# A change to a kernel

A Trainium2 kernel in raw Bass. Each change is traced through the code before it is run; then its result is given, and at the end why.

## The inputs

From the reference program:

~~~python
kernel_name = 'mk_cond_resid_d1_seqx_r2_4bcdfd'
_drawn_inputs = setup_inputs
def setup_inputs(seed: int=0):
    np.random.seed(seed)
    _w = jnp.asarray
    def _rec_inputs():
        import jax
        import jax.numpy as jnp
        _rk = jax.random.key(seed)
        x = 4.136e-05 + 0.9999 * jax.random.normal(jax.random.fold_in(_rk, 1), (32, 512, 512), jnp.float32)
        _lenS = 512 - jax.random.randint(jax.random.fold_in(_rk, 7), (32,), 0, max(1, 512 // 4) + 1, jnp.int32)
        _lenS2 = 512 - jax.random.randint(jax.random.fold_in(_rk, 8), (32,), 0, max(1, 512 // 4) + 1, jnp.int32)
        cond_1024 = -0.00608245 + 1.00131 * jax.random.normal(jax.random.fold_in(_rk, 11), (32, 512), jnp.float32)
        return (x, cond_1024)
    x, cond_1024 = _rec_inputs()
    def _L0_cond_setup():
        import jax, jax.numpy as jnp
        import numpy as np
        B, T, D_IN, V_IN, E = (64, 128, 512, 512, 512)
        key = jax.random.key(seed)
        ks = jax.random.split(key, 16)
        s = 0.01
        return {'video': jax.random.normal(ks[0], (B, V_IN), jnp.float32), 'seq': jax.random.normal(ks[1], (B, T, D_IN), jnp.float32), 'W_z': jax.random.normal(ks[2], (D_IN, E), jnp.float32) * s, 'U_z': jax.random.normal(ks[3], (E, E), jnp.float32) * s, 'C_z': jax.random.normal(ks[4], (V_IN, E), jnp.float32) * s, 'b_z': jnp.zeros((E,), jnp.float32), 'W_r': jax.random.normal(ks[5], (D_IN, E), jnp.float32) * s, 'U_r': jax.random.normal(ks[6], (E, E), jnp.float32) * s, 'C_r': jax.random.normal(ks[7], (V_IN, E), jnp.float32) * s, 'b_r': jnp.zeros((E,), jnp.float32), 'W': jax.random.normal(ks[8], (D_IN, E), jnp.float32) * s, 'U': jax.random.normal(ks[9], (E, E), jnp.float32) * s, 'C': jax.random.normal(ks[10], (V_IN, E), jnp.float32) * s, 'b': jnp.zeros((E,), jnp.float32)}
    _L0_cond_all = _L0_cond_setup()
    _L0_cond_in = {k: v for k, v in _L0_cond_all.items() if k in ('W_z', 'U_z', 'C_z', 'b_z', 'W_r', 'U_r', 'C_r', 'b_r', 'W', 'U', 'C', 'b')}
    del _L0_cond_all
    return {'x': x, 'cond_1024': cond_1024, 'L0_cond_W_z': _L0_cond_in['W_z'], 'L0_cond_U_z': _L0_cond_in['U_z'], 'L0_cond_C_z': _L0_cond_in['C_z'], 'L0_cond_b_z': _L0_cond_in['b_z'], 'L0_cond_W_r': _L0_cond_in['W_r'], 'L0_cond_U_r': _L0_cond_in['U_r'], 'L0_cond_C_r': _L0_cond_in['C_r'], 'L0_cond_b_r': _L0_cond_in['b_r'], 'L0_cond_W': _L0_cond_in['W'], 'L0_cond_U': _L0_cond_in['U'], 'L0_cond_C': _L0_cond_in['C'], 'L0_cond_b': _L0_cond_in['b']}
def setup_inputs(seed=0):
    import zlib
    import numpy as np
    out = dict(_drawn_inputs(seed))
    spreads = {'L0_cond_b_z': (0.0, 0.8), 'L0_cond_b_r': (0.0, 0.8), 'L0_cond_b': (0.0, 0.1)}
    factors = {'L0_cond_W_z': 3.823,
     'L0_cond_U_z': 8.0,
     'L0_cond_C_z': 4.656,
     'L0_cond_W_r': 8.0,
     'L0_cond_U_r': 8.0,
     'L0_cond_C_r': 8.0}
    for name, (base, spread) in spreads.items():
        noise = np.random.default_rng([zlib.crc32(name.encode()), seed]).standard_normal(out[name].shape)
        drawn = base * np.exp(spread * noise) if base else spread * noise
        out[name] = jnp.asarray(drawn.astype(out[name].dtype))
    for name, factor in factors.items():
        out[name] = (out[name] * factor).astype(out[name].dtype)
    return out
~~~

## The kernel

This version passes the check below.

~~~python
import concourse.bass as bass
from concourse import mybir
from contextlib import ExitStack
def conditioned_gru_residual_kernel(nc, x, cond, W_z, U_z, C_z, b_z, W_r, U_r, C_r, b_r, W_h, U_h, C_h, b_h, out):
    f32, f16, bf16, i32 = mybir.dt.float32, mybir.dt.float16, mybir.dt.bfloat16, mybir.dt.int32
    ALU, ACT, AX = mybir.AluOpType, mybir.ActivationFunctionType, mybir.AxisListType
    B, T, D = x.shape
    E = U_z.shape[1]
    P = 128
    J = P // B
    Q = P // B
    N = E // J
    G = 3
    R, Z, C = 0, 1, 2
    BANK = 512
    SET = 4
    BLOCK = 8
    BODY = 8
    BUFS = 4
    OUTS = 2
    STEPS = BLOCK * BODY
    PASSES = T // STEPS
    SLOTS = 4
    HALVES = 2
    PARTS = ((0, 0), (0, 1), (1, 0))
    GROUPS = Q * len(PARTS)
    BEFORE_C = 3
    PE_SLOT, DVE_SLOT = 0, 8
    BY_QUEUE = {nc.sync.engine: (0, 2), nc.scalar.engine: (1, 3)}
    POW = 14
    LEAST = 2.0 ** -60
    SETS = T // SET
    TOTAL_STEP, POWER_STEP, DOWN_STEP = 0, 1, 2
    SUM_STEP, WHOLE_STEP, HIGH_STEP, TURN_AHEAD = 0, 1, 2, 3
    UZ, UR = G, G + 1
    SPLITS = (R, Z, C, UR, UZ)
    GATES = 2
    W_GATES, W_C, U_GATES = 0, 1, 2
    SCALES = ((R, Z), (C,), (UZ, UR))
    SCALE_OF = {g: k for k, group in enumerate(SCALES) for g in group}
    assert D == E and J * N == E and Q * B == N and T % STEPS == 0
    x_rows = x.rearrange("b (n t) (j e) -> n j b t e", t=BLOCK, j=J)
    out_rows = out.rearrange("b (n t) (j e) -> n j b t e", t=BLOCK, j=J)
    ctx = ExitStack()
    with ctx:
        def sb(name, shape, dt=f32):
            return ctx.enter_context(nc.sbuf_tensor(name, shape, dt))
        def sem(name):
            return ctx.enter_context(nc.semaphore(name))
        u = sb("u", [P, G, Q, E])
        w_stage = sb("w_stage", [P, G, Q, E])
        w = [sb(n, [P, G, Q, E], f16) for n in ("w_hi", "w_lo")]
        uz = [sb(n, [P, Q, E], f16) for n in ("uz_hi", "uz_lo")]
        ur = [sb(n, [P, Q, E], f16) for n in ("ur_hi", "ur_lo")]
        h_hi, h_lo = sb("h_hi", [P, N], f16), sb("h_lo", [P, N], f16)
        gates_up, gates_down, gates_minus = sb("gates_up", [P, 1]), sb("gates_down", [P, 1]), sb("gates_minus", [P, 1])
        c_w = sb("c_w", [P, G, Q, E])
        x_nat = [sb(f"x_nat{n}", [P, BLOCK, N]) for n in range(BUFS)]
        result = [sb(f"result{n}", [P, BLOCK, N]) for n in range(OUTS)]
        x_abs = sb("x_abs", [P, SET * N], bf16)
        x_sum = sb("x_sum", [P, 3])
        x_pow, x_up, x_down = ([sb(f"{n}{k}", [P, c]) for k in range(2)] for n, c in (("x_pow", 1), ("x_up", 1), ("x_down", 2)))
        x_whole = [sb(f"x_whole{k}", [P, SET * N]) for k in range(2)]
        table = sb("table", [P, 1])
        x_parts = [sb(f"x_parts{k}", [P, SET * N, 2], f16) for k in range(2)]
        x_t = sb("x_t", [P, SET, N, 2], f16)
        row_sum, all_sum = sb("row_sum", [P, B]), sb("all_sum", [P, B])
        w_top = sb("w_top", [P, len(SPLITS)])
        w_pow, w_up, w_down = (sb(n, [P, len(SCALES)]) for n in ("w_pow", "w_up", "w_down"))
        state = sb("state", [P, SLOTS, N])
        h_t = sb("h_t", [P, N])
        reset = sb("reset", [P, N])
        reset_t = sb("reset_t", [P, N])
        gate_r, gate_z, gate_c = sb("gate_r", [P, N]), sb("gate_z", [P, N]), sb("gate_c", [P, N])
        keep, kept, taken = sb("keep", [P, N]), sb("kept", [P, N]), sb("taken", [P, N])
        cond_nat = sb("cond_nat", [P, N])
        cond_t = sb("cond_t", [P, N])
        bias = sb("bias", [P, G, N])
        base = sb("base", [P, G, N])
        zeros = sb("zeros", [P, BANK], f16)
        banks = [ctx.enter_context(nc.psum_tensor(f"banks{k}", [P, GATES, BANK], f32)) for k in range(2)]
        c_bank = ctx.enter_context(nc.psum_tensor("c_bank", [P, HALVES, BANK], f32))
        p_bank = [ctx.enter_context(nc.psum_tensor(f"p_bank{k}", [P, BANK], f32)) for k in range(2)]
        def cell(k, g):
            return banks[k][:, g, 0:N]
        s_state_zero, s_zeros = sem("s_state_zero"), sem("s_zeros")
        s_cond_in, s_bias_in = sem("s_cond_in"), sem("s_bias_in")
        s_c_in, s_w_in, s_u_in = ([sem(f"{n}{g}") for g in range(G)] for n in ("s_c_in", "s_w_in", "s_u_in"))
        s_cond_t, s_base_mm, s_base, s_bits = sem("s_cond_t"), sem("s_base_mm"), sem("s_base"), sem("s_bits")
        x_in = [sem(f"x_in{n}") for n in range(BUFS)]
        result_out = [sem(f"result_out{n}") for n in range(OUTS)]
        s_row_sum, s_all_sum = sem("s_row_sum"), sem("s_all_sum")
        s_w_top, s_w_total, s_w_link, s_w_up, s_w_hi, s_w_lo = (
            sem(n) for n in ("s_w_top", "s_w_total", "s_w_link", "s_w_up", "s_w_hi", "s_w_lo"))
        h_hi_ready, h_lo_ready, s_gates_scale = sem("h_hi_ready"), sem("h_lo_ready"), sem("s_gates_scale")
        x_whole_ready, x_down_ready = sem("x_whole_ready"), sem("x_down_ready")
        x_summed, x_totaled, x_link, x_scaled = sem("x_summed"), sem("x_totaled"), sem("x_link"), sem("x_scaled")
        x_hi_ready, x_lo_ready, x_t_ready = sem("x_hi_ready"), sem("x_lo_ready"), sem("x_t_ready")
        seeded, c_seeded, projected = sem("seeded"), sem("c_seeded"), sem("projected")
        r_mm, z_mm, c_mm = sem("r_mm"), sem("z_mm"), sem("c_mm")
        r_gate, z_keep, z_gate, c_gate = sem("r_gate"), sem("z_keep"), sem("z_gate"), sem("c_gate")
        reset_ready, reset_t_ready = sem("reset_ready"), sem("reset_t_ready")
        kept_ready, taken_ready = sem("kept_ready"), sem("taken_ready")
        h_ready, h_t_ready, out_ready = sem("h_ready"), sem("h_t_ready"), sem("out_ready")
        def stage_of(g):
            return u[:, Z] if g == UZ else u[:, R] if g == UR else w_stage[:, g]
        def split_of(g, part_):
            return uz[part_][:] if g == UZ else ur[part_][:] if g == UR else w[part_][:, g]
        def half(a):
            return slice(N // HALVES * a, N // HALVES * (a + 1))
        def base_cell(g):
            return c_bank[:, 0, 0:N] if g == C else cell(1, g)
        def half_cols(j, a):
            return slice(N * j + N // HALVES * a, N * j + N // HALVES * (a + 1))
        def in_halves(tile):
            return tile.rearrange("p (a n) -> p a n", a=HALVES)
        def part(j):
            return slice(B * j, B * (j + 1))
        def cols(c):
            return slice(N * c, N * (c + 1))
        def load_weights(queue, tile, source, done):
            rows = source.rearrange("(j q s) e -> j s q e", j=J, q=Q)
            for p in BY_QUEUE[queue.engine]:
                queue.dma_start(tile[part(p)], rows[p]).then_inc(done, 16)
        block = ctx.enter_context(nc.Block())
        @block.sync
        def _(sp):
            def load_x(n, j):
                for p in range(J):
                    sp.dma_start(x_nat[j][part(p)], x_rows[n, p]).then_inc(x_in[j], 16)
            load_weights(sp, w_stage[:, R], W_r, s_w_in[R])
            load_weights(sp, w_stage[:, Z], W_z, s_w_in[Z])
            load_x(0, 0)
            load_weights(sp, w_stage[:, C], W_h, s_w_in[C])
            sp.dma_start(cond_nat[:], cond.rearrange("b (j e) -> j b e", j=J)).then_inc(s_cond_in, 16)
            load_weights(sp, u[:, Z], U_z, s_u_in[Z])
            load_weights(sp, u[:, R], U_r, s_u_in[R])
            for g, b in enumerate((b_r, b_z, b_h)):
                sp.dma_start(bias[:, g], b.rearrange("(j e) -> j e", j=J).unsqueeze(1).to_broadcast([J, B, N])).then_inc(s_bias_in, 16)
            for g, c in enumerate((C_r, C_z, C_h)):
                load_weights(sp, c_w[:, g], c, s_c_in[g])
            load_weights(sp, u[:, C], U_h, s_u_in[C])
            for n in range(1, BUFS):
                load_x(n, n)
            def block_of_steps(i, j, last):
                n = i * BODY + j
                if last and j == BODY - 1:
                    sp.wait_ge(out_ready, T - 1)
                    for p in range(J):
                        sp.dma_start(out_rows[n, p][:, 0:BLOCK - 1], result[j % OUTS][part(p), 0:BLOCK - 1])\
                            .then_inc(result_out[j % OUTS], 16)
                    sp.wait_ge(out_ready, T)
                    sp.dma_start(out_rows[n][:, :, BLOCK - 1], result[j % OUTS][:, BLOCK - 1]).then_inc(result_out[j % OUTS], 16)
                    return
                sp.wait_ge(out_ready, BLOCK * (n + 1) if last else sp.snap(BLOCK * n + BLOCK))
                if not (last and j >= BODY - BUFS):
                    load_x(n + BUFS, j % BUFS)
                for p in range(J):
                    sp.dma_start(out_rows[n, p], result[j % OUTS][part(p)]).then_inc(result_out[j % OUTS], 16)
            with nc.Fori(0, PASSES - 1, engines=[sp.engine], hint_back_edge=True) as i:
                for j in range(BODY):
                    block_of_steps(i, j, False)
            for j in range(BODY):
                block_of_steps(PASSES - 1, j, True)
            for n in range(OUTS):
                sp.wait_ge(result_out[n], 16 * J * (T // BLOCK // OUTS) + (16 if n == OUTS - 1 else 0))
        @block.gpsimd
        def _(pool):
            nc.gpsimd.memset(state[:], 0.0).then_inc(s_state_zero, 1)
            nc.gpsimd.memset(h_t[:], 0.0).then_inc(s_state_zero, 1)
            nc.gpsimd.memset(zeros[:], 0.0).then_inc(s_zeros, 1)
            nc.gpsimd.memset(all_sum[:], 1.0).then_inc(s_all_sum, 1)
            nc.gpsimd.memset(row_sum[:], 0.0).then_inc(s_row_sum, 1)
            for p in range(J):
                pool.wait_ge(s_row_sum, p + 1)
                nc.gpsimd.affine_select(out=row_sum[:], in_=row_sum[:], compare_op=ALU.not_equal, fill=1.0, base=-B * p,
                                        pattern=[[-1, B]], channel_multiplier=1).then_inc(s_row_sum, 1)
            pool.wait_ge(s_state_zero, 2)
            pool.sem_inc(h_t_ready, HALVES)
            def rest_of_x(k, part_of):
                return nc.gpsimd.tensor_tensor(x_parts[k][:, part_of, 1], x_whole[k][:, part_of], x_parts[k][:, part_of, 0],
                                               ALU.subtract)
            pool.wait_ge(x_hi_ready, 1)
            rest_of_x(0, slice(0, SET * N)).then_inc(x_lo_ready, SET)
            def step(i, tt, first, last):
                s = i * STEPS + tt
                j, t = divmod(tt, BLOCK)
                m, c = tt // SET + 1, tt % SET
                now = s + 1 if first or last else pool.snap(s + 1)
                pool.wait_ge(z_keep, now)
                nc.gpsimd.tensor_tensor(kept[:], keep[:], state[:, (tt - 1) % SLOTS], ALU.mult).then_inc(kept_ready, 1)
                if not (last and m == STEPS // SET):
                    if c == 0:
                        sets = i * (STEPS // SET) + (m + 1)
                        pool.wait_ge(x_hi_ready, sets if first or last else pool.snap(sets))
                    rest_of_x(m % 2, cols(c)).then_inc(x_lo_ready, 1)
                o = j % OUTS
                if t == 0 and (j >= OUTS or not first):
                    pool.wait_ge(result_out[o], 16 * J * (i * (BODY // OUTS) + j // OUTS))
                pool.wait_ge(h_ready, HALVES * (s + 1) if first or last else pool.snap(HALVES * s + HALVES))
                if not (last and tt == STEPS - 1):
                    pool.wait_ge(h_lo_ready, HALVES * (s + 2) if first or last else pool.snap(HALVES * s + 2 * HALVES))
                nc.gpsimd.tensor_tensor(result[o][:, t], x_nat[j % BUFS][:, t], state[:, tt % SLOTS], ALU.add)\
                    .then_inc(out_ready, 1)
            for tt in range(STEPS):
                step(0, tt, True, False)
            with nc.Fori(1, PASSES - 1, engines=[pool.engine], hint_back_edge=True) as i:
                for tt in range(STEPS):
                    step(i, tt, False, False)
            for tt in range(STEPS):
                step(PASSES - 1, tt, False, True)
        @block.tensor
        def _(pe):
            def product(out, turned, weights, first=False, halves=None):
                for q in range(Q):
                    if halves is not None and q % (Q // HALVES) == 0:
                        pe.wait_ge(*halves[q * HALVES // Q])
                    for j in range(J):
                        last = nc.tensor.matmul(out[part(j)], turned[:, part(q)], weights[:, q, cols(j)],
                                                start=first and q == 0, stop=q == Q - 1, skip_group_check=True)
                return last
            def candidate_product(halves):
                for h in range(HALVES):
                    pe.wait_ge(*halves[h])
                    qs = range(Q // HALVES * h, Q // HALVES * (h + 1))
                    order = [(q, a) for a in range(HALVES) for q in qs] if h else [(q, a) for q in qs for a in range(HALVES)]
                    for q, a in order:
                        for j in range(J):
                            last = nc.tensor.matmul(c_bank[part(j), a, 0:N // HALVES], reset_t[:, part(q)],
                                                    u[:, C, q, half_cols(j, a)], start=False, stop=q == Q - 1,
                                                    skip_group_check=True)
                        if q == Q - 1:
                            last.then_inc(c_mm, 1)
            def project(k, c, g0, g1):
                for f in range(g0, g1):
                    q, (a, b) = f // len(PARTS), PARTS[f % len(PARTS)]
                    for j in range(J):
                        last = nc.tensor.matmul(p_bank[k][part(j), 0:G * N], x_t[:, c, part(q), a],
                                                w[b][:, :, q, cols(j)], start=f == 0, stop=f == GROUPS - 1,
                                                skip_group_check=True)
                    if f == GROUPS - 1:
                        last.then_inc(projected, 1)
            def total(out, ones, of):
                for n, column in enumerate(of):
                    for j in range(J):
                        last = nc.tensor.matmul(out[part(j)], ones[:], column, start=n == 0, stop=n == len(of) - 1,
                                                skip_group_check=True)
                return last
            def clear_bits(cells):
                nc.tensor.matmul(cells, zeros[:, 0:P], zeros[:, 0:N], start=True, stop=True).then_inc(s_bits, 1)
            def total_x(k, c, of, sets):
                pe.wait_ge(x_summed, sets)
                total(p_bank[k][:, G * N + c:G * N + c + 1], row_sum, [x_sum[:, of:of + 1]]).then_inc(x_totaled, 1)
            def reset_product(out, halves):
                passes = [(h, a, b) for h in range(HALVES) for a in range(2) for b in range(2 - a)]
                for n, (h, a, b) in enumerate(passes):
                    if b == 0:
                        pe.wait_ge((h_hi_ready, h_lo_ready)[a], halves[h])
                    for q in range(Q // HALVES * h, Q // HALVES * (h + 1)):
                        for j in range(J):
                            last = nc.tensor.matmul(out[part(j)], (h_hi, h_lo)[a][:, part(q)], ur[b][:, q, cols(j)],
                                                    start=False, stop=n == len(passes) - 1 and q == Q - 1,
                                                    skip_group_check=True)
                return last
            def update_product(out):
                for a, b in PARTS:
                    for q in range(Q):
                        for j in range(J):
                            last = nc.tensor.matmul(out[part(j)], (h_hi, h_lo)[a][:, part(q)], uz[b][:, q, cols(j)],
                                                    start=False, stop=q == Q - 1, skip_group_check=True)
                return last
            def total_w(k):
                pe.wait_ge(s_w_top, sum(len(group) for group in SCALES[:k + 1]))
                total(banks[0][:, Z, k:k + 1], all_sum, [w_top[:, g:g + 1] for g in SCALES[k]]).then_inc(s_w_total, 1)
            pe.wait_ge(s_all_sum, 1)
            total_w(W_GATES)
            pe.wait_ge(s_w_up, W_GATES + 1)
            total_w(W_C)
            pe.wait_ge(s_row_sum, J + 1)
            for m in range(2):
                total_x(1, m, 1 + m, m + 1)
            pe.wait_ge(s_w_up, W_C + 1)
            total_w(U_GATES)
            pe.wait_ge(s_cond_t, 1)
            for g in range(G):
                pe.wait_ge(s_c_in[g], 16 * Q)
                product(base_cell(g), cond_t, c_w[:, g], first=True).then_inc(s_base_mm, 1)
            pe.wait_ge(s_w_up, U_GATES + 1)
            pe.wait_ge(s_zeros, 1)
            for g in range(GATES):
                clear_bits(cell(0, g))
            clear_bits(c_bank[:, 1, 0:N])
            pe.wait_ge(s_w_hi, G)
            pe.wait_ge(s_w_lo, G)
            for s in range(2):
                pe.wait_ge(x_t_ready, s + 1)
                project(s, s, 0, GROUPS)
            pe.wait_ge(seeded, 1)
            pe.sem_inc(r_mm, 1)
            pe.sem_inc(z_mm, 1)
            pe.wait_ge(c_seeded, 1)
            pe.sem_inc(c_mm, HALVES)
            pe.wait_ge(x_t_ready, 3)
            total_x(TOTAL_STEP % 2, 0, 0, 3)
            project(0, 2, 0, GROUPS)
            pe.wait_ge(s_w_hi, len(SPLITS))
            pe.wait_ge(s_w_lo, len(SPLITS))
            pe.wait_ge(s_u_in[C], 16 * Q)
            def step(m, tt):
                s = m * SET + tt
                c, k = tt % SET, tt % 2
                now = pe.snap(s + 1)
                halves = [pe.snap(HALVES * s + (a + 1)) for a in range(HALVES)]
                pe.wait_ge(seeded, now)
                reset_product(cell(k, R), halves).then_inc(r_mm, 1)
                update_product(cell(k, Z)).then_inc(z_mm, 1)
                pe.wait_ge(c_seeded, now)
                if c == TOTAL_STEP:
                    total_x(TOTAL_STEP % 2, 0, 0, pe.snap(m + (tt // SET + 3)))
                pe.wait_ge(x_t_ready, pe.snap(s + 3))
                project(k, (c + 2) % SET, 0, BEFORE_C)
                candidate_product([(reset_t_ready, a) for a in halves])
                project(k, (c + 2) % SET, BEFORE_C, GROUPS)
            with nc.Fori(0, SETS, engines=[pe.engine], hint_back_edge=True, head_slot={pe.engine: PE_SLOT}) as m:
                for tt in range(1, SET + 1):
                    step(m, tt)
        @block.scalar
        def _(act):
            def set_of(m):
                return x_nat[m // 2 % BUFS][:, m % 2 * SET:(m % 2 + 1) * SET]
            def sum_x(m, c):
                nc.scalar.activation(x_abs[:], set_of(m), ACT.Abs, accum_out=x_sum[:, c:c + 1]).then_inc(x_summed, 1)
            def whole_x(m):
                nc.scalar.activation(x_whole[m % 2][:], set_of(m), ACT.Copy, scale=x_up[m % 2][:]).then_inc(x_whole_ready, 1)
            def high_x(m):
                nc.scalar.activation(x_parts[m % 2][:, :, 0], set_of(m), ACT.Copy, scale=x_up[m % 2][:])\
                    .then_inc(x_hi_ready, 1)
            load_weights(act, w_stage[:, R], W_r, s_w_in[R])
            load_weights(act, w_stage[:, Z], W_z, s_w_in[Z])
            load_weights(act, w_stage[:, C], W_h, s_w_in[C])
            load_weights(act, u[:, Z], U_z, s_u_in[Z])
            load_weights(act, u[:, R], U_r, s_u_in[R])
            act.wait_ge(x_in[0], 16 * J)
            sum_x(0, 1)
            act.wait_ge(x_summed, 1)
            sum_x(1, 2)
            for g, c in enumerate((C_r, C_z, C_h)):
                load_weights(act, c_w[:, g], c, s_c_in[g])
            load_weights(act, u[:, C], U_h, s_u_in[C])
            def high_w(g):
                k = SCALE_OF[g]
                act.wait_ge(s_w_up, k + 1)
                nc.scalar.activation(split_of(g, 0), stage_of(g), ACT.Copy, scale=w_up[:, k:k + 1]).then_inc(s_w_hi, 1)
            high_w(R)
            high_w(Z)
            for m in range(2):
                act.wait_ge(x_scaled, m + 1)
                whole_x(m)
                high_x(m)
            high_w(C)
            high_w(UR)
            high_w(UZ)
            nc.scalar.activation(table[:], w_up[:, 0:1], ACT.Sigmoid)
            act.wait_ge(s_gates_scale, 1)
            def step(i, tt, last, first=False):
                s = i * STEPS + tt
                k = tt % 2
                now = s + 1 if first or last else act.snap(s + 1)
                for a in range(HALVES):
                    act.wait_ge(h_t_ready, HALVES * s + (a + 1) if first or last else act.snap(HALVES * s + (a + 1)))
                    nc.scalar.activation(h_hi[:, half(a)], h_t[:, half(a)], ACT.Copy, scale=2.0 ** POW)\
                        .then_inc(h_hi_ready, 1)
                act.wait_ge(r_mm, now)
                for a in range(HALVES):
                    nc.scalar.activation(gate_r[:, half(a)], banks[k][:, R, half(a)], ACT.Sigmoid, scale=gates_down[:])\
                        .then_inc(r_gate, 1)
                act.wait_ge(z_mm, now)
                nc.scalar.activation(keep[:], cell(k, Z), ACT.Sigmoid, scale=gates_minus[:]).then_inc(z_keep, 1)
                nc.scalar.activation(gate_z[:], cell(k, Z), ACT.Sigmoid, scale=gates_down[:]).then_inc(z_gate, 1)
                if last and tt == STEPS - 1:
                    act.sem_inc(h_hi_ready, HALVES)
                for a in range(HALVES):
                    act.wait_ge(c_mm, HALVES * s + (a + 1) if first or last else act.snap(HALVES * s + (a + 1)))
                    nc.scalar.activation(gate_c[:, half(a)], c_bank[:, a, 0:N // HALVES], ACT.Tanh).then_inc(c_gate, 1)
                def count(v):
                    return v if first or last else act.snap(v)
                def more(sets):
                    return not (last and tt // SET + sets >= STEPS // SET)
                m, t = divmod(tt, SET)
                now_m = i * (STEPS // SET) + m
                if first and tt == 0:
                    act.wait_ge(x_in[1], 16 * J)
                    act.wait_ge(x_summed, 2)
                    sum_x(2, 0)
                if t == SUM_STEP and not more(3):
                    act.sem_inc(x_summed, 1)
                if t == SUM_STEP and more(3):
                    act.wait_ge(x_totaled, count(now_m + 3))
                    if (m + 3) % 2 == 0:
                        b, u_ = divmod((m + 3) // 2, BUFS)
                        act.wait_ge(x_in[u_], count(16 * J * (i * (BODY // BUFS) + b + 1)))
                    sum_x(m + 3, 0)
                if t == WHOLE_STEP and more(2):
                    act.wait_ge(x_scaled, count(now_m + 3))
                    act.wait_ge(x_lo_ready, count(SET * now_m + SET))
                    whole_x(m + 2)
                if t == HIGH_STEP and more(2):
                    act.wait_ge(x_t_ready, count(SET * now_m + SET))
                    high_x(m + 2)
            for tt in range(SET):
                step(0, tt, False, True)
            with nc.Fori(0, PASSES - 1, engines=[act.engine], hint_back_edge=True) as i:
                nc.scalar.activation(table[:], gates_minus[:], ACT.Sigmoid)
                for tt in range(SET, STEPS + SET):
                    step(i, tt, False)
            for tt in range(SET, STEPS):
                step(PASSES - 1, tt, True)
        @block.vector
        def _(dve):
            V = nc.vector
            links = [0]
            def link(op):
                op.then_inc(s_w_link, 1)
                links[0] += 1
                dve.wait_ge(s_w_link, links[0])
            def up_of(out, power, pow_=POW):
                return V.tensor_scalar(out.bitcast(i32), power.bitcast(i32), -1.0, float((254 + pow_) << 23),
                                       ALU.mult, ALU.add)
            def exponent_of(out, power):
                return V.tensor_scalar(out.bitcast(i32), power.bitcast(i32), 0x7F800000, None, ALU.bitwise_and)
            def power_x(k, total, m, count):
                dve.wait_ge(x_totaled, count(m + 1))
                exponent_of(x_pow[k][:], total).then_inc(x_link, 1)
            def least_x(k, m, count):
                dve.wait_ge(x_link, count(2 * m + 1))
                V.tensor_scalar(x_pow[k][:], x_pow[k][:], LEAST, None, ALU.max).then_inc(x_link, 1)
            def up_x(k, m, count):
                dve.wait_ge(x_link, count(2 * m + 2))
                up_of(x_up[k][:], x_pow[k][:]).then_inc(x_scaled, 1)
            def scale_down(k):
                V.tensor_scalar(x_down[k][:], w_down[:, 0:2], x_pow[k][:], None, ALU.mult).then_inc(x_down_ready, 1)
            def turn_x(k, c, sets):
                dve.wait_ge(x_lo_ready, sets)
                V.transpose(x_t[:, c].rearrange("p n a -> p (n a)").bitcast(i32),
                            x_parts[k][:, cols(c)].rearrange("p n a -> p (n a)").bitcast(i32)).then_inc(x_t_ready, 1)
            def seed_gates(k, d):
                V.scalar_tensor_tensor(banks[k][:, :, 0:N], p_bank[k][:, 0:GATES * N].rearrange("p (g n) -> p g n", g=GATES),
                                       x_down[d][:, W_GATES:W_GATES + 1], base[:, 0:GATES], ALU.mult, ALU.add)\
                    .then_inc(seeded, 1)
            def seed_c(k, d):
                V.scalar_tensor_tensor(c_bank[:, :, 0:N // HALVES], in_halves(p_bank[k][:, cols(C)]),
                                       x_down[d][:, W_C:W_C + 1], in_halves(base[:, C]), ALU.mult, ALU.add)\
                    .then_inc(c_seeded, 1)
            def top_of_w(g):
                dve.wait_ge((s_u_in[Z] if g == UZ else s_u_in[R] if g == UR else s_w_in[g]), 16 * J)
                V.tensor_reduce(w_top[:, g:g + 1], stage_of(g), AX.XY, ALU.max, apply_absolute_value=True)\
                    .then_inc(s_w_top, 1)
            def scale_of_w(k):
                dve.wait_ge(s_w_total, k + 1)
                power = w_pow[:, k:k + 1]
                link(V.tensor_copy(power, banks[0][:, Z, k:k + 1]))
                link(exponent_of(power, power))
                link(V.tensor_scalar(power, power, LEAST, None, ALU.max))
                up_of(w_up[:, k:k + 1], power).then_inc(s_w_up, 1)
                link(V.tensor_scalar(w_down[:, k:k + 1], power, 2.0 ** (-2 * POW), None, ALU.mult))
            def rest_of_w(m):
                g = SPLITS[m]
                k = SCALE_OF[g]
                dve.wait_ge(s_w_hi, m + 1)
                flat = [t.rearrange("p q e -> p (q e)") for t in (split_of(g, 1), stage_of(g), split_of(g, 0))]
                V.scalar_tensor_tensor(flat[0], flat[1], w_up[:, k:k + 1], flat[2], ALU.mult, ALU.subtract)\
                    .then_inc(s_w_lo, 1)
            def scales_of_gates():
                link(V.tensor_copy(gates_down[:], w_down[:, U_GATES:U_GATES + 1]))
                link(V.tensor_scalar(gates_minus[:], gates_down[:], -1.0, None, ALU.mult))
                dve.sem_inc(s_gates_scale, 1)
                link(up_of(gates_up[:], w_pow[:, U_GATES:U_GATES + 1], 2 * POW))
                link(V.tensor_scalar(w_down[:, W_GATES:W_GATES + 1], w_down[:, W_GATES:W_GATES + 1], gates_up[:], None,
                                     ALU.mult))
                dve.wait_ge(s_bias_in, 16 * G)
                link(V.tensor_scalar(bias[:, 0:GATES], bias[:, 0:GATES], gates_up[:], None, ALU.mult))
            def bases():
                dve.wait_ge(s_base_mm, GATES)
                V.scalar_tensor_tensor(base[:, 0:GATES], banks[1][:, :, 0:N], gates_up[:], bias[:, 0:GATES], ALU.mult, ALU.add)\
                    .then_inc(s_base, 1)
                dve.wait_ge(s_base_mm, G)
                V.tensor_tensor(base[:, C], base_cell(C), bias[:, C], ALU.add).then_inc(s_base, 1)
            top_of_w(R)
            top_of_w(Z)
            scale_of_w(W_GATES)
            top_of_w(C)
            dve.wait_ge(s_cond_in, 16)
            V.transpose(cond_t[:], cond_nat[:]).then_inc(s_cond_t, 1)
            scale_of_w(W_C)
            dve.wait_ge(x_totaled, 2)
            for m in range(2):
                power_x(m, p_bank[1][:, G * N + m:G * N + m + 1], m, int)
                least_x(m, m, int)
                up_x(m, m, int)
            top_of_w(UZ)
            top_of_w(UR)
            rest_of_w(0)
            scale_of_w(U_GATES)
            rest_of_w(1)
            for c in range(TURN_AHEAD):
                turn_x(0, c, SET)
            rest_of_w(2)
            scales_of_gates()
            scale_down(0)
            bases()
            rest_of_w(3)
            dve.wait_ge(s_base, 2)
            dve.wait_ge(x_down_ready, 1)
            dve.wait_ge(projected, 1)
            seed_gates(0, 0)
            dve.wait_ge(s_bits, GATES + 1)
            def begin(i, tt, last):
                s = i * STEPS + tt
                m, t = divmod(tt, SET)
                now_m = i * (STEPS // SET) + m
                def count(v):
                    return v if last else dve.snap(v)
                now = count(s + 1)
                def more(sets):
                    return not (last and m + sets >= STEPS // SET)
                for a in range(HALVES):
                    dve.wait_ge(h_hi_ready, count(HALVES * s + (a + 1)))
                    V.scalar_tensor_tensor(h_lo[:, half(a)], h_t[:, half(a)], 2.0 ** POW, h_hi[:, half(a)], ALU.mult,
                                           ALU.subtract).then_inc(h_lo_ready, 1)
                seed_c(tt % 2, m % 2)
                if t == POWER_STEP and more(2):
                    dve.wait_ge(projected, count(s + 2))
                    power_x(m % 2, p_bank[TOTAL_STEP % 2][:, G * N:G * N + 1], now_m + 2, count)
                if t == DOWN_STEP and more(1):
                    scale_down((m + 1) % 2)
            def go_on(i, tt, last):
                s = i * STEPS + tt
                m, t = divmod(tt, SET)
                now_m = i * (STEPS // SET) + m
                old, new = state[:, (tt - 1) % SLOTS], state[:, tt % SLOTS]
                def count(v):
                    return v if last else dve.snap(v)
                now = count(s + 1)
                def more(sets):
                    return not (last and m + sets >= STEPS // SET)
                for a in range(HALVES):
                    ready = count(HALVES * s + (a + 1))
                    dve.wait_ge(r_gate, ready)
                    V.tensor_tensor(reset[:, half(a)], gate_r[:, half(a)], old[:, half(a)], ALU.mult).then_inc(reset_ready, 1)
                    dve.wait_ge(reset_ready, ready)
                    V.transpose(reset_t[:, half(a)], reset[:, half(a)]).then_inc(reset_t_ready, 1)
                if t == POWER_STEP and more(2):
                    least_x(m % 2, now_m + 2, count)
                if not (last and tt == STEPS - 1):
                    if t == SET - 1:
                        dve.wait_ge(x_down_ready, count(now_m + 2))
                    dve.wait_ge(projected, count(s + 2))
                    seed_gates((tt + 1) % 2, (tt + 1) // SET % 2)
                if t == POWER_STEP and more(2):
                    up_x(m % 2, now_m + 2, count)
                dve.wait_ge(kept_ready, now)
                if last and tt >= STEPS - TURN_AHEAD:
                    dve.sem_inc(x_t_ready, 1)
                else:
                    ahead_m, c = divmod(tt + TURN_AHEAD, SET)
                    turn_x(ahead_m % 2, c, count(s + (TURN_AHEAD + 1)))
                ready = [count(HALVES * s + (a + 1)) for a in range(HALVES)]
                def take(a):
                    dve.wait_ge(c_gate, ready[a])
                    V.tensor_tensor(taken[:, half(a)], gate_c[:, half(a)], gate_z[:, half(a)], ALU.mult).then_inc(taken_ready, 1)
                def renew(a):
                    dve.wait_ge(taken_ready, ready[a])
                    V.tensor_tensor(new[:, half(a)], taken[:, half(a)], kept[:, half(a)], ALU.add).then_inc(h_ready, 1)
                def turn(a):
                    dve.wait_ge(h_ready, ready[a])
                    V.transpose(h_t[:, half(a)], new[:, half(a)]).then_inc(h_t_ready, 1)
                take(0)
                renew(0)
                take(1)
                turn(0)
                if last and tt == STEPS - 1:
                    dve.sem_inc(seeded, 1)
                    dve.sem_inc(c_seeded, 1)
                    dve.sem_inc(h_lo_ready, HALVES)
                    dve.sem_inc(reset_t_ready, HALVES)
                renew(1)
                turn(1)
            begin(0, 0, True)
            rest_of_w(4)
            with nc.Fori(0, PASSES - 1, engines=[dve.engine], hint_back_edge=True, head_slot={dve.engine: DVE_SLOT}) as i:
                for tt in range(STEPS):
                    go_on(i, tt, False)
                    begin(i, tt + 1, False)
            for tt in range(STEPS):
                go_on(PASSES - 1, tt, True)
                if tt < STEPS - 1:
                    begin(PASSES - 1, tt + 1, True)
_INS = ["x", "cond_1024", "L0_cond_W_z", "L0_cond_U_z", "L0_cond_C_z", "L0_cond_b_z", "L0_cond_W_r", "L0_cond_U_r",
        "L0_cond_C_r", "L0_cond_b_r", "L0_cond_W", "L0_cond_U", "L0_cond_C", "L0_cond_b"]
def kernel(**inputs):
    import numpy as _np
    import concourse.bacc as _bacc
    from concourse import mybir as _mybir
    from concourse.bass_utils import run_bass_kernel_spmd as _run
    nc = _bacc.Bacc("TRN2", target_bir_lowering=False, num_devices=1)
    arrays, args = {}, []
    for name in _INS:
        a = _np.ascontiguousarray(inputs[name])
        arrays[f"in_{name}_dram"] = a
        args.append(nc.dram_tensor(f"in_{name}_dram", a.shape, _mybir.dt.from_np(a.dtype), kind="ExternalInput").ap())
    shape = inputs["x"].shape
    args.append(nc.dram_tensor("out_dram", shape, _mybir.dt.float32, kind="ExternalOutput").ap())
    conditioned_gru_residual_kernel(nc, *args)
    r = _run(nc, [arrays], core_ids=[0])
    return r.results[0]["out_dram"]
~~~

## The check

Each version is built for the chip and then run in the instruction-level simulator with its race detector on. The run must end, and the outputs must be finite and agree with the reference within bounds. A version can fail by a data race, a semaphore race, a deadlock, NaN or inf, wrong values, a read of memory that it has not written, or a refusal by the build. The simulator fills memory that was never written with NaN and refuses most reads of bytes that still belong to an earlier tile.

## Change 1, to the kernel above

~~~diff
--- before.py
+++ after.py
@@ -31,6 +31,7 @@
     LEAST = 2.0 ** -60
     SETS = T // SET
     TOTAL_STEP, POWER_STEP, DOWN_STEP = 0, 1, 2
+    TOTAL_BANK = (TOTAL_STEP + 1) % 2
     SUM_STEP, WHOLE_STEP, HIGH_STEP, TURN_AHEAD = 0, 1, 2, 3
     UZ, UR = G, G + 1
     SPLITS = (R, Z, C, UR, UZ)
@@ -301,7 +302,7 @@
             pe.wait_ge(c_seeded, 1)
             pe.sem_inc(c_mm, HALVES)
             pe.wait_ge(x_t_ready, 3)
-            total_x(TOTAL_STEP % 2, 0, 0, 3)
+            total_x(TOTAL_BANK, 0, 0, 3)
             project(0, 2, 0, GROUPS)
             pe.wait_ge(s_w_hi, len(SPLITS))
             pe.wait_ge(s_w_lo, len(SPLITS))
@@ -315,11 +316,11 @@
                 reset_product(cell(k, R), halves).then_inc(r_mm, 1)
                 update_product(cell(k, Z)).then_inc(z_mm, 1)
                 pe.wait_ge(c_seeded, now)
-                if c == TOTAL_STEP:
-                    total_x(TOTAL_STEP % 2, 0, 0, pe.snap(m + (tt // SET + 3)))
                 pe.wait_ge(x_t_ready, pe.snap(s + 3))
                 project(k, (c + 2) % SET, 0, BEFORE_C)
                 candidate_product([(reset_t_ready, a) for a in halves])
+                if c == TOTAL_STEP:
+                    total_x(TOTAL_BANK, 0, 0, pe.snap(m + (tt // SET + 3)))
                 project(k, (c + 2) % SET, BEFORE_C, GROUPS)
             with nc.Fori(0, SETS, engines=[pe.engine], hint_back_edge=True, head_slot={pe.engine: PE_SLOT}) as m:
                 for tt in range(1, SET + 1):
@@ -530,7 +531,7 @@
                 seed_c(tt % 2, m % 2)
                 if t == POWER_STEP and more(2):
                     dve.wait_ge(projected, count(s + 2))
-                    power_x(m % 2, p_bank[TOTAL_STEP % 2][:, G * N:G * N + 1], now_m + 2, count)
+                    power_x(m % 2, p_bank[TOTAL_BANK][:, G * N:G * N + 1], now_m + 2, count)
                 if t == DOWN_STEP and more(1):
                     scale_down((m + 1) % 2)
             def go_on(i, tt, last):
~~~

### Trace

1. Hunks in order.
 - Constants: `TOTAL_BANK = (TOTAL_STEP + 1) % 2` is 1.
 - Tensor prefix: the third total goes to `p_bank[1]` column 384 (G*N = 3*128) instead of `p_bank[0]`.
 - Tensor step: the `c == TOTAL_STEP` total moves from after `pe.wait_ge(c_seeded, now)` to between `candidate_product` and the rest of `project`, into `p_bank[1]`.
 - Vector `begin`: `power_x` reads `p_bank[1]` column 384.
 - Waits on `x_summed`, `x_totaled` and `projected` keep their values.

2. Layout. `p_bank[k]` is [128, 512] fp32, which is 2 KiB, one bank. Columns 0..383 hold a projection and column 384 the total. `TOTAL_BANK` is defined in the outer function before use, and one-column operands have the same form as before, so the build has nothing new to refuse.

3. Does the total break an open accumulation group? At PE tt=4, c=0 and k=0, so `project` has an open group in `p_bank[0]` after f=0..2. The total has `start=True`; the Trainium skill's PSUM page says this clears the written bits of its bank and quadrants, not the data. It lands in `p_bank[1]`, where the group closed in PE step 3. Data stays, and the next `project(1, ...)` begins with `start=f == 0`. Column 384 is not overwritten by columns 0..383. Values survive.

4. Can the later total hang something? PE step 4 waits `x_summed` >= 0+1+3 = 4, reached by ACT step 0 (`sum_x(3)`). ACT step 4 waits `x_totaled` >= 4 only after its tanh on `c_mm`, and `candidate_product` does not need the total. `begin(5)` waits `projected` >= 7, raised after the total in PE step 4. No cycle forms. In the prefix, the third total waits `x_summed` >= 3, from ACT step 0, whose `r_mm`, `z_mm` and `c_mm` were already given by `sem_inc`.

5. Who else uses `p_bank[1]` around PE step 4? Projections: prefix s=0 to bank 0, s=1 to bank 1, step 2 to bank 0; PE step 1 makes step 3's, and PE step 3 makes step 5's in bank 1. So during PE step 4 bank 1 holds step 5's projection, still to be read by `seed_gates(1, ...)` in `go_on(4)` and `seed_c(1, ...)` in `begin(5)`.

6. Is `seed_gates` for step 5 ordered against the total? DVE `go_on(4)` raises `reset_t_ready` to 10, then waits `projected` >= 6, already reached at PE step 3 (2, 3, 4, 5, 6), and reads `p_bank[1]` columns 0..255. PE waits `reset_t_ready` 10 in the second half of `candidate_product`, issues 16 matmuls, then the total. PE's `seeded` wait in this step was for 5, whereas this read raises 6. `x_summed` 4 dates from ACT step 0. Nothing orders the DVE read with the PE write. The columns differ, but they share a bank and all quadrants, and the Trainium skill says disjoint columns of one bank still collide.

7. Is `seed_c` for step 5 also loose? It follows `h_hi_ready` 12, issued by ACT step 5 after ACT step 4's `x_totaled` >= 4 wait. That pair is ordered by `act.wait_ge(x_totaled, count(now_m + 3))`.

8. Is the moved `power_x` safe from the next projection? In `begin(5)`, `seed_c` raises `c_seeded` to 6, and only afterwards does `power_x` wait `projected` >= 7 and read bank 1 column 384. PE step 5 has k=1: it needs `seeded` 6, `h_lo_ready` 12, `c_seeded` 6 and `x_t_ready` 8 (3 + `go_on` 0..4), all raised before `power_x`. Then `project(1, 3, 0, 3)` writes `p_bank[1]`. No wait holds it behind `power_x`. In the old code the total sat in bank 0, whose next writer, PE step 6, waits `c_seeded` 7 from `begin(6)`, after `power_x`; that edge is lost. The pattern recurs every set until the last ones, where `more(2)` drops `power_x`.

9. First trip: the prefix total 3 and `seed_gates` for step 1 in `go_on(0)` (`projected` >= 2) are likewise tied only through `r_gate` and ACT's later sum, so this pair is unordered too. `begin(1)`'s `power_x` against PE step 1's `project(1, 3, ...)` repeats step 8.

10. Weighing. Numbers and progress hold, but two PE/DVE pairs on `p_bank[1]` have no semaphore between them. On some schedules the pair of step 6 may sit apart in time, since 16 matmuls come before the total. The forecast is a PSUM bank conflict reported as a data race, first around the step 0 or 1 accesses.

Verdict before the run: it fails with a data race (chance of passing: 17 in 100).

### Result

The version failed with a data race.

~~~text
PsumBankConflict: PSUM bank conflict (core 0): DVE READ(p_bank1) and the earlier PE WRITE(p_bank1) both use PSUM bank 7, partitions 0-31, and nothing orders them: the earlier instruction is PE instruction #176 and engine DVE is only synchronized with PE instructions through #175.
Prior Instruction I-2496 :  PE Matmult wait:S[x_summed]>=3 out=[dt.float32@p_bank1_set+384:[[512, 32], [1, 1]]] in=[dt.float32@x_sum_set:[[3, 128], [1, 1]], dt.float32@row_sum_set:[[32, 128], [1, 32]]] start_tensor_calc=True stop_tensor_calc=True tile_size=(128, 32) tile_position=(0, 0) 
Current Instruction I-6179 : DVE TensorScalarPtr wait:S[projected]>=R[DVE_tmp_6176] out=[dt.float32@banks1_set:[[1024, 128], [512, 2], [1, 128]]] in=[dt.float32@p_bank1_set:[[512, 128], [1, 256]], dt.float32@x_down0_set:[[2, 128], [1, 1]], dt.float32@base_set:[[384, 128], [1, 256]]] op0=AluOpType.mult reverse0=False op1=AluOpType.add reverse1=False apply_transpose=False is_tensor_scalar_addr=False is_scalar_tensor_tensor=True is_tensor_tensor_scan=False negate_second_output=False  update:S[seeded]++1
~~~

## Trying a fix

Step 9 found this pair: the PE write with `x_summed`>=3 at `p_bank1`+384 is the prefix total, and the DVE read is `seed_gates` for step 1. Waits on `seeded` cure it and step 6; for step 8 `power_x` goes before `seed_c`, and for the last totals a wait for `x_totaled` does.

~~~diff
--- before.py
+++ after.py
@@ -303,4 +303,5 @@
             pe.sem_inc(c_mm, HALVES)
             pe.wait_ge(x_t_ready, 3)
+            pe.wait_ge(seeded, 2)
             total_x(TOTAL_BANK, 0, 0, 3)
             project(0, 2, 0, GROUPS)
@@ -321,4 +322,5 @@
                 candidate_product([(reset_t_ready, a) for a in halves])
                 if c == TOTAL_STEP:
+                    pe.wait_ge(seeded, pe.snap(s + 2))
                     total_x(TOTAL_BANK, 0, 0, pe.snap(m + (tt // SET + 3)))
                 project(k, (c + 2) % SET, BEFORE_C, GROUPS)
@@ -529,8 +531,9 @@
                     V.scalar_tensor_tensor(h_lo[:, half(a)], h_t[:, half(a)], 2.0 ** POW, h_hi[:, half(a)], ALU.mult,
                                            ALU.subtract).then_inc(h_lo_ready, 1)
+                if t == POWER_STEP:
+                    dve.wait_ge(x_totaled, count(now_m + 3))
+                    if more(2):
+                        power_x(m % 2, p_bank[TOTAL_BANK][:, G * N:G * N + 1], now_m + 2, count)
                 seed_c(tt % 2, m % 2)
-                if t == POWER_STEP and more(2):
-                    dve.wait_ge(projected, count(s + 2))
-                    power_x(m % 2, p_bank[TOTAL_BANK][:, G * N:G * N + 1], now_m + 2, count)
                 if t == DOWN_STEP and more(1):
                     scale_down((m + 1) % 2)
@@ -581,5 +584,5 @@
                 turn(0)
                 if last and tt == STEPS - 1:
-                    dve.sem_inc(seeded, 1)
+                    dve.sem_inc(seeded, 2)
                     dve.sem_inc(c_seeded, 1)
                     dve.sem_inc(h_lo_ready, HALVES)
~~~

Each total now follows the `seed_gates` read of `p_bank[1]`, and `seed_c` follows the total and `power_x`, so `c_seeded` also holds back the next projection. No cycle appears: `go_on` raises `seeded` without the total. PE step T needs `seeded` T+2, which the final increment of 2 supplies. The remaining risk is a missed pair or a build limit from the added waits; a pass is likely. Chance of passing: 86 in 100.

The patched version passed the check.

The run confirms that the patched order passes; it was not run on a chip. The patch cures the fault and keeps the total late and in `p_bank[1]`. It adds order: PE waits for `seed_gates` before the total, and DVE for the total before `seed_c`. The changes for step 6, for step 8 and for the last sets were not tested alone. Where `power_x` runs, it repeats the `x_totaled` wait just before it. Only the PE steps with a total wait for `seeded` T+2, and the final increment of 2 is needed by the last of them, PE step 512.

## Why change 1 failed

The rule is the PSUM page's in the Trainium skill: two engines on one bank and quadrant may collide even at disjoint columns. Before the change the totals that it moves sat in `p_bank[0]`: the prefix total's next DVE reader, `power_x` in `begin(1)`, waited `projected` >= 3, raised after it, and `seed_gates(0, ...)` in `go_on(1)` followed. A chip could raise the collision error if the two accesses overlap; the actual timing was not run.

The trace in hindsight. The forecast was right, and steps 6, 8 and 9 hold. The message settles the first pair of step 9. The second pair there and the faults of steps 6 and 8 were not reported, but the code supports them. Step 7's order rests on ACT's `x_totaled` wait, which `more(3)` drops in the last three sets; there `seed_c` was unordered too, a third kind of pair that the two of step 10 leave out. In the patched version DVE itself waits `x_totaled` before that `seed_c`, and `power_x`, where it runs, stands before it, so `c_seeded` holds back PE's next projection.

To carry over. When a small result is moved to another PSUM bank or later in the engine's order, list every other engine's access to that bank in the same quadrants and find, for each, the semaphore or chain of semaphores that orders it with the moved write and with the bank's next writer, in the last trips too; disjoint columns do not help. If an accumulation group is open in the same bank and quadrant at its new place, check its start flag too.
